# A change to a kernel

A Trainium2 kernel in Tile for eight cores. Each change is traced through the code before it is run; then its result is given, and at the end why.

## The inputs

From the reference program:

~~~python
kernel_name = 'mk_recurrent_d1_jaxref_r8_b968c3'
_drawn_inputs = setup_float32
def setup_float32(seed: int=0):
    np.random.seed(seed)
    _w = jnp.asarray
    def _L0_attn_setup():
        import jax, jax.numpy as jnp
        import numpy as np
        H, P, N, DM = (32, 64, 64, 128)
        DI = H * P
        TH = H * (N // 2)
        DPROJ = 2 * DI + 2 * N + H + TH + H
        def _rms(x, w, eps=1e-05):
            return x * jax.lax.rsqrt(jnp.mean(x * x, -1, keepdims=True) + eps) * w
        key = jax.random.key(0)
        ks = jax.random.split(key, 5)
        return {'u': jax.random.normal(ks[0], (2, 256, DM), jnp.float32), 'in_proj_w': jax.random.normal(ks[1], (DPROJ, DM), jnp.float32) * (1.0 / np.sqrt(DM)), 'dt_bias': jax.random.normal(ks[2], (H,), jnp.float32), 'A_log': jnp.log(jax.random.uniform(ks[3], (H,), jnp.float32, 1.0, 16.0)), 'D': jnp.ones((H,), jnp.float32), 'B_norm_w': jnp.ones((N,), jnp.float32), 'C_norm_w': jnp.ones((N,), jnp.float32), 'B_bias': jnp.ones((H, N), jnp.float32), 'C_bias': jnp.ones((H, N), jnp.float32), 'norm_w': jnp.ones((DI,), jnp.float32), 'out_proj_w': jax.random.normal(ks[4], (DM, DI), jnp.float32) * (1.0 / np.sqrt(DI))}
    _L0_attn_in = _L0_attn_setup()
    def _L0_ffn_setup():
        import jax, jax.numpy as jnp
        import numpy as np
        FP8_E4M3_MAX = 448.0
        def fake_quant_fp8(t):
            amax = jnp.max(jnp.abs(t))
            scale = FP8_E4M3_MAX / jnp.maximum(amax, 1e-12)
            q = (t * scale).astype(jnp.float8_e4m3fn).astype(jnp.float32)
            return q / scale
        key = jax.random.key(0)
        k1, k2, k3 = jax.random.split(key, 3)
        d_in, d_out = (128, 128)
        x = jax.random.normal(k1, (4, 1024, d_in), dtype=jnp.float32)
        weight = jax.random.normal(k2, (d_out, d_in), dtype=jnp.float32) * (1.0 / np.sqrt(d_in))
        bias = jax.random.normal(k3, (d_out,), dtype=jnp.float32) * 0.01
        return {'x': x, 'weight': weight, 'bias': bias}
    _L0_ffn_in = _L0_ffn_setup()
    _d = {'L0_attn_u': _L0_attn_in['u'], 'L0_attn_in_proj_w': _L0_attn_in['in_proj_w'], 'L0_attn_dt_bias': _L0_attn_in['dt_bias'], 'L0_attn_A_log': _L0_attn_in['A_log'], 'L0_attn_D': _L0_attn_in['D'], 'L0_attn_B_norm_w': _L0_attn_in['B_norm_w'], 'L0_attn_C_norm_w': _L0_attn_in['C_norm_w'], 'L0_attn_B_bias': _L0_attn_in['B_bias'], 'L0_attn_C_bias': _L0_attn_in['C_bias'], 'L0_attn_norm_w': _L0_attn_in['norm_w'], 'L0_attn_out_proj_w': _L0_attn_in['out_proj_w'], 'L0_ffn_weight': _L0_ffn_in['weight'], 'L0_ffn_bias': _L0_ffn_in['bias']}
    _x0 = _d['L0_attn_u']
    _d['L0_attn_u'] = jax.random.normal(jax.random.fold_in(jax.random.key(0), 1), (4, 1024, 128), dtype=_x0.dtype)
    del _x0
    return _d
def setup_float32(seed=0):
    import zlib
    import numpy as np
    out = dict(_drawn_inputs(seed))
    spreads = {'L0_attn_D': (1.0, 0.6),
     'L0_attn_B_norm_w': (1.0, 0.6),
     'L0_attn_C_norm_w': (1.0, 0.6),
     'L0_attn_B_bias': (1.0, 0.6),
     'L0_attn_C_bias': (1.0, 0.6),
     'L0_attn_norm_w': (1.0, 0.2)}
    factors = {'L0_ffn_bias': 8.0}
    for name, (base, spread) in spreads.items():
        noise = np.random.default_rng([zlib.crc32(name.encode()), seed]).standard_normal(out[name].shape)
        drawn = base * np.exp(spread * noise) if base else spread * noise
        out[name] = jnp.asarray(drawn.astype(out[name].dtype))
    for name, factor in factors.items():
        out[name] = (out[name] * factor).astype(out[name].dtype)
    return out
def setup_inputs():
    return {k: jnp.asarray(v).astype(jnp.bfloat16) for k, v in setup_float32(0).items()}
~~~

## The kernel

This version passes the check below.

~~~python
from contextlib import ExitStack
import numpy as np
import ml_dtypes
from concourse import mybir
import concourse.bass as bass
F = mybir.dt.float32
H = mybir.dt.bfloat16
H16 = mybir.dt.float16
I32 = mybir.dt.int32
A = mybir.AluOpType
AF = mybir.ActivationFunctionType
X = mybir.AxisListType.X
NCH = 8
MAGIC = float(1.5 * 2 ** 23)
TWO_PI = 6.2831845
INV_2PI = float(1.0 / (2.0 * np.pi))
def input_shard_spec():
    return {
        "L0_attn_dt_bias": ("hbm",),
        "L0_attn_A_log": ("hbm",),
        "L0_attn_D": ("hbm",),
        "L0_attn_B_bias": ("hbm", None),
        "L0_attn_C_bias": ("hbm", None),
        "L0_attn_norm_w": ("hbm",),
        "L0_attn_out_proj_w": (None, "hbm"),
    }
def _tables():
    bf = ml_dtypes.bfloat16
    i = np.arange(128)
    eye = np.eye(128)
    upper = (i[:, None] <= i[None, :]).astype(np.float64)
    um = np.concatenate([upper, np.ones((128, 384))], 1)
    q = i % 32
    z = np.zeros((128, 4, 128))
    for j in range(4):
        z[i, j, 32 * j + q] = 1.0
    neg = np.where(np.arange(32)[None, :] < q[:, None], -1e30, 0.0)
    sel = np.zeros((128, 4, 4, 32))
    for x in range(2):
        for v in range(2):
            for j in range(32):
                sel[x * 64 + v * 32 + j, 2 * x + v, :, j] = 1.0
    tb = np.concatenate([eye, um, z.reshape(128, 512), np.tile(neg, (1, 4)), sel.reshape(128, 512)], 1).astype(bf)
    tf = np.concatenate([upper, np.ones((128, 128)), eye], 1).astype(np.float32)
    rl = np.zeros((128, 10, 4, 128))
    for r in range(4):
        for j in range(12):
            rl[32 * r + 3 + j, 0:8, j % 4, :] = 1.0
        rl[32 * r:32 * r + 3, 8:10] = 1.0
        for j in range(3):
            rl[32 * r + 15 + j, 0:8, :, 32 * j:32 * j + 32] = -1e30
            rl[32 * r + 15 + j, 8:10, :, 32 * j + 32:] = 1.0
    half = (i // 32) % 2
    mk = np.stack([half == 0, half == 1], 1).astype(np.float32)
    tf = np.concatenate([tf, mk], 1).astype(np.float32)
    return tb, tf, rl.reshape(128, 10 * 512).astype(bf)
def kernel(tc, ins, outs):
    nc = tc.nc
    V, S, G, T = nc.vector, nc.scalar, nc.gpsimd, nc.tensor
    u = ins["L0_attn_u"]
    W = ins["L0_attn_in_proj_w"]
    out = outs[0]
    tb_np, tf_np, rl_np = _tables()
    pid = nc.sync.partition_id()
    hg = pid % 2
    bt = pid // 2
    with tc.sbuf_pool(name="k", bufs=1) as kp, \
            tc.sbuf_pool(name="kE", bufs=8) as kE, \
            tc.sbuf_pool(name="kA", bufs=8) as kA, \
            tc.tile_pool(name="dr", bufs=1, space=bass.MemoryType.DRAM) as dr, \
            tc.psum_pool(name="pg", bufs=3) as pg, \
            tc.psum_pool(name="pf", bufs=1) as pf, \
            tc.psum_pool(name="pq", bufs=4) as pq:
        def bank(name="bk"):
            return pg.tile([128, 512], F, name=name, tag="bk")
        def bank16():
            return pg.tile([128, 1024], H, name="bk16", tag="bk")
        def bankf():
            return pf.tile([128, 512], F, name="bf", tag="bf")
        def bankf16():
            return pf.tile([128, 1024], H, name="bf16", tag="bf")
        def bankq(name="bq"):
            return pq.tile([128, 512], F, name=name, tag="Sb")
        LNEXP = "natural_log_exp_and_others"
        SILU = "silu_and_others"
        Br = [kp.tile([128, 2, 2, 512], H, name=f"Br{g}") for g in range(4)]
        Cr = [kp.tile([128, 2, 2, 512], H, name=f"Cr{g}") for g in range(4)]
        base = {}
        right = ExitStack()
        early = ExitStack()
        order = ExitStack()
        with tc.sbuf_pool(name="ka", bufs=1) as ka:
            ka1 = early.enter_context(tc.sbuf_pool(name="ka1", bufs=1, side="right"))
            xt = kp.tile([128, 8, 128], H, name="xt")
            nc.sync.dma_start(out=xt[:], in_=u[bass.ds(bt, 1), :, :].rearrange("o (c p) d -> p (o c) d", p=128))
            tb = kp.tile([128, 1792], H, name="tb")
            nc.scalar.dma_start(out=tb[:], in_=nc.inline_tensor(tb_np, name="tb_const")[:, :])
            eye, UM, selr = tb[:, 0:128], tb[:, 128:640], tb[:, 1280:1792]
            zsel = tb[:, 640:1152].rearrange("p (j s) -> p j s", j=4)
            neg = tb[:, 1152:1280].rearrange("p (g t) -> p g t", g=4)
            hpi = kp.tile([128, 1], F, name="hpi")
            G.memset(hpi[:], float(np.pi / 2))
            mg = kp.tile([128, 1], F, name="mg")
            G.memset(mg[:], MAGIC)
            epst = kp.tile([128, 1], F, name="epst")
            G.memset(epst[:], 1e-5)
            ones = kp.tile([128, 512], H, name="ones")
            G.memset(ones[:], 1.0)
            wsm = ka1.tile([128, 2, 128], H, name="wsm")
            nc.sync.dma_start(out=wsm[:, 0, :], in_=W[4096:4224, :])
            wth = ka1.tile([128, 4, 128], H, name="wth")
            nc.sync.dma_start(out=wth[:], in_=W[bass.ds(hg * 512 + 4256, 512), :].rearrange("(q p) d -> p q d", p=128))
            nc.sync.dma_start(out=wsm[0:16, 1, :], in_=W[bass.ds(hg * 16 + 4224, 16), :])
            nc.sync.dma_start(out=wsm[16:32, 1, :], in_=W[bass.ds(hg * 16 + 5280, 16), :])
            bcw = kp.tile([128, 1], H, name="bcw")
            G.dma_start(out=bcw[0:64], in_=ins["L0_attn_B_norm_w"][:].unsqueeze(1))
            G.dma_start(out=bcw[64:128], in_=ins["L0_attn_C_norm_w"][:].unsqueeze(1))
            dtb = kp.tile([128, 16], H, name="dtb")
            G.dma_start(out=dtb[:], in_=ins["L0_attn_dt_bias"][:].partition_broadcast(128))
            alg = kp.tile([128, 16], H, name="alg")
            G.dma_start(out=alg[:], in_=ins["L0_attn_A_log"][:].partition_broadcast(128))
            bia = ka1.tile([8, 4, 64], H, name="bia")
            G.dma_start(out=bia[0:4], in_=ins["L0_attn_B_bias"][:, :].rearrange("(g m) n -> g m n", m=4))
            G.dma_start(out=bia[4:8], in_=ins["L0_attn_C_bias"][:, :].rearrange("(g m) n -> g m n", m=4))
            tf = kp.tile([128, 386], F, name="tf")
            nc.sync.dma_start(out=tf[:], in_=nc.inline_tensor(tf_np, name="tf_const")[:, :])
            U32, ones32, eye32, half = tf[:, 0:128], tf[:, 128:256], tf[:, 256:384], tf[:, 384:386]
            wf = ka.tile([128, 128], H, name="wf")
            nc.sync.dma_start(out=wf[:], in_=ins["L0_ffn_weight"][:, :])
            wx = ka.tile([128, 8, 128], H, name="wx")
            nc.sync.dma_start(out=wx[:], in_=W[bass.ds(hg * 1024 + 2048, 1024), :].rearrange("(q p) d -> p q d", p=128))
            wz = ka.tile([128, 8, 128], H, name="wz")
            nc.sync.dma_start(out=wz[:], in_=W[bass.ds(hg * 1024, 1024), :].rearrange("(q p) d -> p q d", p=128))
            RL = kp.tile([128, 10 * 512], H, name="RL")
            R, L = RL[:, 0:4096], RL[:, 4096:5120]
            nc.sync.dma_start(out=RL[:], in_=nc.inline_tensor(rl_np, name="rl_const")[:, :])
            bin_ = ka.tile([16, 2, 64], H, name="bin_")
            nc.sync.dma_start(out=bin_[:, 1, :], in_=ins["L0_attn_B_bias"][:, :])
            nc.sync.dma_start(out=bin_[:, 0, :], in_=ins["L0_attn_C_bias"][:, :])
            Db = kp.tile([128, 16], H, name="Db")
            G.dma_start(out=Db[:], in_=ins["L0_attn_D"][:].partition_broadcast(128))
            fb = kp.tile([128, 128], H, name="fb")
            G.dma_start(out=fb[:], in_=ins["L0_ffn_bias"][:].partition_broadcast(128))
            nwn = ka.tile([8, 128], H, name="nwn")
            nc.sync.dma_start(out=nwn[:], in_=ins["L0_attn_norm_w"][:].rearrange("(i r) -> i r", i=8))
            wo = ka.tile([128, 1024], H, name="wo")
            nc.sync.dma_start(out=wo[:], in_=ins["L0_attn_out_proj_w"][:, :])
            order.enter_context(tc.manual_schedule(engines={mybir.EngineType.Activation}))
            S.preload_act_table_set(LNEXP)
            st = ka1.tile([128, 8, 6], F, name="st")
            mv = ka1.tile([128, 8, 2], F, name="mv")
            for c in range(NCH):
                V.bn_stats(st[:, c, :], xt[:, c, :])
            for c in range(NCH):
                V.bn_aggr(mv[:, c, :], st[:, c, :])
            rstd = kp.tile([128, 8], F, name="rstd")
            S.activation(rstd[:], mv[:, :, 1], AF.Ln, bias=epst[:, 0:1])
            S.activation(rstd[:], rstd[:], AF.Exp, scale=-0.5)
            nmr = kp.tile([128, 8], F, name="nmr")
            V.scalar_tensor_tensor(nmr[:], mv[:, :, 0], -1.0, rstd[:], op0=A.mult, op1=A.mult)
            xn = ka1.tile([128, 8, 128], H, name="xn")
            for c in range(NCH):
                if c % 2 == 0:
                    V.tensor_scalar(xn[:, c, :], xt[:, c, :], rstd[:, c:c + 1], nmr[:, c:c + 1], op0=A.mult, op1=A.add)
                else:
                    S.activation(xn[:, c, :], xt[:, c, :], AF.Identity, scale=rstd[:, c:c + 1], bias=nmr[:, c:c + 1])
            def wT(name, src_list, cols, bank16=bank16, copy=None):
                dst = ka.tile([128, cols], H, name=name, tag="tmp1" if name == "xqT" else name)
                ps = bank16()
                o = 0
                for s_, n in src_list:
                    T.transpose(ps[:, o:o + n], s_, tb[0:n, 0:n])
                    o += n
                (copy or V.tensor_copy)(dst[:], ps[:, 0:cols])
                return dst
            wbcT = wT("wbcT", [(wsm[:, 0, :], 128), (wsm[0:32, 1, :], 32)], 160)
            wthT = wT("wthT", [(wth[:, i, :], 128) for i in range(4)], 512)
            xnT = ka.tile([128, 1026], H, name="xnT")
            G.memset(xnT[:, 1024:1026], 0.0)
            for h in range(2):
                ps = bank16()
                for i in range(4):
                    T.transpose(ps[:, i * 128:i * 128 + 128], xn[:, 4 * h + i, :], eye)
                V.tensor_copy(xnT[:, h * 512:h * 512 + 512], ps[:, 0:512])
            chi = ka.tile([128, 1024], H, name="chi")
            clo = ka.tile([128, 1024], H, name="clo")
            for h in range(2):
                ps = bankq()
                for c in range(4 * h):
                    T.matmul(ps[:], lhsT=xn[:, c, :], rhs=ones[:], start=(c == 0), stop=False)
                for i in range(4):
                    T.matmul(ps[:, i * 128:512], lhsT=xn[:, 4 * h + i, :], rhs=UM[:, 0:512 - 128 * i],
                             start=(h == 0 and i == 0), stop=(i == 3))
                sl = slice(h * 512, h * 512 + 512)
                S.activation(chi[:, sl], ps[:], AF.Copy, scale=INV_2PI)
                V.scalar_tensor_tensor(clo[:, sl], ps[:], INV_2PI, chi[:, sl], op0=A.mult, op1=A.subtract)
            bcwf = ka.tile([128, 1], F, name="bcwf")
            G.tensor_copy(bcwf[:], bcw[:])
            ms = ka1.tile([128, 8, 2], F, name="ms")
            Bn = ka1.tile([128, 8, 2, 64], H, name="Bn")
            pbc = []
            for h in range(2):
                ps = bank()
                pbc.append(ps)
                for i in range(4):
                    c = 4 * h + i
                    T.matmul(ps[:, i * 128:i * 128 + 128], lhsT=xnT[:, c * 128:c * 128 + 128], rhs=wbcT[:, 0:128], start=True, stop=True)
                sq = ka1.tile([128, 8, 64], F, name="sq")
                S.activation(sq[:].rearrange("p a n -> p (a n)"), ps[:], AF.Square, scale=0.125)
                V.tensor_reduce(ms[:, 4 * h:4 * h + 4, :].rearrange("p a b -> p (a b)"), sq[:], axis=X, op=A.add)
            S.activation(ms[:], ms[:], AF.Ln, bias=epst[:, 0:1])
            S.activation(ms[:], ms[:], AF.Exp, scale=-0.5)
            for h in range(2):
                V.tensor_tensor(Bn[:, 4 * h:4 * h + 4].rearrange("p c x n -> p (c x) n"),
                                pbc[h][:].rearrange("p (a n) -> p a n", n=64),
                                ms[:, 4 * h:4 * h + 4, :].rearrange("p a b -> p (a b)").unsqueeze(2).to_broadcast([128, 8, 64]), op=A.mult)
            bi2 = ka1.tile([8, 2, 4, 32], H, name="bi2")
            for v in range(2):
                G.tensor_copy(bi2[:, v], bia[:, :, v * 32:v * 32 + 32])
            bcol = kp.tile([128, 2, 8], F, name="bcol")
            ps = bank16()
            for v in range(2):
                T.transpose(ps[:, v * 8:v * 8 + 8], bi2[:, v].rearrange("p m j -> p (m j)"), tb[0:8, 0:8])
            V.tensor_copy(bcol[:].rearrange("p v a -> p (v a)"), ps[:, 0:16])
            BnT = ka.tile([128, 1024], H, name="BnT")
            for h in range(2):
                ps = bank16()
                for i in range(4):
                    T.transpose(ps[:, i * 128:i * 128 + 128], Bn[:, 4 * h + i].rearrange("p x n -> p (x n)"), eye)
                V.tensor_scalar(BnT[:, h * 512:h * 512 + 512], ps[:, 0:512], bcwf[:, 0:1], None, op0=A.mult)
            for x_ in range(2):
                for v in range(2):
                    base[x_, v] = kp.tile([128, 1024], H, name=f"base{x_}{v}")
            def base_half(h):
                for x_ in range(2):
                    for v in range(2):
                        ps = bank()
                        T.matmul(ps[:], lhsT=selr[:, (2 * x_ + v) * 128:(2 * x_ + v) * 128 + 128], rhs=BnT[:, h * 512:h * 512 + 512], start=True, stop=True)
                        (S.copy if h else V.tensor_copy)(base[x_, v][:, h * 512:h * 512 + 512], ps[:])
            early.close()
            kw, kw2, kt = (right.enter_context(tc.sbuf_pool(name=n_, bufs=b_, side="right", reuse_waits="tile")) for n_, b_ in (("kw", 1), ("kw2", 2), ("kt", 5)))
            trig, red, ecs = {}, {}, {}
            def reduce_angle(g, h):
                sl = slice(h * 512, h * 512 + 512)
                ps = bankq()
                T.matmul(ps[:], lhsT=wthT[:, g * 128:g * 128 + 128], rhs=chi[:, sl], start=True, stop=False)
                T.matmul(ps[:], lhsT=wthT[:, g * 128:g * 128 + 128], rhs=clo[:, sl], start=False, stop=True)
                rr = kw2.tile([128, 512], F, name="rr")
                S.activation(rr[:], ps[:], AF.Identity, bias=mg[:, 0:1])
                f = kA.tile([128, 512], H16, name="f", tag="Ec")
                V.scalar_tensor_tensor(f[:], rr[:], MAGIC, ps[:], op0=A.subtract, op1=A.subtract)
                fa = kA.tile([128, 512], H16, name="fa", tag="Ec")
                V.tensor_scalar(fa[:].bitcast(mybir.dt.int16), f[:].bitcast(mybir.dt.int16), 0x7FFF, None, op0=A.bitwise_and)
                red[g, h] = f, fa
            def sincos(g, h):
                f, fa = red[g, h]
                t = kt.tile([128, 2, 512], H, name="trig")
                S.activation(t[:, 1, :], f[:], AF.Sin, scale=-TWO_PI)
                S.activation(t[:, 0, :], fa[:], AF.Sin, scale=-TWO_PI, bias=hpi[:, 0:1])
                trig[g, h] = t
            def rope(g, h):
                sl = slice(h * 512, h * 512 + 512)
                t = trig[g, h]
                vb, t2 = {}, {}
                for x_ in range(2):
                    vb[x_] = kw2.tile([128, 2, 512], H, name=f"vb{x_}")
                    t2[x_] = kw2.tile([128, 2, 512], H, name=f"t2{x_}")
                for v in (1, 0):
                    V.tensor_scalar(vb[0][:, v, :], base[0, v][:, sl], bcol[:, v, g:g + 1], None, op0=A.add)
                G.tensor_tensor(t2[0][:, 0, :], vb[0][:, 1, :], t[:, 1, :], op=A.mult)
                for v in range(2):
                    V.tensor_scalar(vb[1][:, v, :], base[1, v][:, sl], bcol[:, v, 4 + g:5 + g], None, op0=A.add)
                V.tensor_tensor(t2[0][:, 1, :], vb[0][:, 1, :], t[:, 0, :], op=A.mult)
                for x_, dstp in ((1, Cr), (0, Br)):
                    d = dstp[g][:, h]
                    V.tensor_tensor(d, vb[x_][:, 0, :].unsqueeze(1).to_broadcast([128, 2, 512]), t[:], op=A.mult)
                    if x_ == 1:
                        for v in range(2):
                            V.tensor_tensor(t2[1][:, v, :], vb[1][:, 1, :], t[:, 1 - v, :], op=A.mult)
                    for v in range(2):
                        V.tensor_tensor(d[:, v, :], d[:, v, :], t2[x_][:, v, :], op=A.add if v else A.subtract)
            def decayed(g, h, kw, kw2):
                ecx = kw.tile([128, 4, 4, 32], H, name="ecx")
                G.tensor_copy(ecx[:], ecA[:, 4 * h:4 * h + 4, 4 * g:4 * g + 4].unsqueeze(3).to_broadcast([128, 4, 4, 32]))
                ps = bankq()
                for i in range(4):
                    T.matmul(ps[:, i * 128:i * 128 + 128], lhsT=ecx[:, i].rearrange("p m j -> p (m j)"), rhs=eye, start=True, stop=True)
                ec = kw2.tile([128, 512], H, name="ec")
                S.copy(ec[:], ps[:])
                G.tensor_tensor(Er[g][:, h], Cr[g][:, h], ec[:].unsqueeze(1).to_broadcast([128, 2, 512]), op=A.mult)
            def angles(h):
                reduce_angle(0, h)
                reduce_angle(1, h)
                S.preload_act_table_set(SILU)
                sincos(0, h)
                reduce_angle(2, h)
                sincos(1, h)
                reduce_angle(3, h)
                sincos(2, h)
                sincos(3, h)
            Er = [kp.tile([128, 2, 2, 512], H, name=f"Er{g}") for g in range(4)]
            angles(0)
            base_half(0)
            wzT = wT("wzT", [(wz[:, i, :], 128) for i in range(8)], 1024, copy=S.copy)
            wxT = wT("wxT", [(wx[:, i, :], 128) for i in range(8)], 1024, copy=S.copy)
            S.preload_act_table_set(LNEXP)
            Es = {}
            def decay(c):
                pss = [bankq() for m in range(4)]
                for m in range(4):
                    T.matmul(pss[m][:], lhsT=L[32 * m:32 * m + 18, c * 128:c * 128 + 128], rhs=R[32 * m:32 * m + 18, c * 512:c * 512 + 512], start=True, stop=False)
                for j in range(4):
                    for m in range(4):
                        T.matmul(pss[m][:].rearrange("p (g t) -> p g t", g=4)[:, :, 32 * j:32 * j + 32], lhsT=zsel[32 * m:32 * m + 32, j, :],
                                 rhs=neg[32 * m:32 * m + 32], start=False, stop=(j == 3))
                Ec = []
                for m in range(4):
                    e_ = (kA if c & 2 else kE).tile([128, 512], H, name="Ec", tag="Ec")
                    S.activation(e_[:], pss[m][:], AF.Exp)
                    Ec.append(e_)
                Es[c] = Ec
            psD = bank("psD")
            psDv = psD[:].rearrange("p (c k h) -> p c k h", k=4, h=16)
            for c in range(NCH):
                for sft in range(2):
                    T.matmul(psD[:, c * 64 + sft * 32:c * 64 + sft * 32 + 32],
                             lhsT=xnT[:, c * 128 + sft:c * 128 + sft + 128], rhs=wbcT[:, 128:160], start=True, stop=True)
            pv = psD[:].rearrange("p (a k h) -> p a k h", k=2, h=16)
            dtv = ka.tile([128, 16, 16], F, name="dtv")
            V.tensor_tensor(dtv[:], pv[:, :, 0, :], dtb[:].unsqueeze(1).to_broadcast([128, 16, 16]), op=A.add)
            na = ka.tile([128, 16, 16], F, name="na")
            V.scalar_tensor_tensor(na[:], dtv[:], -1.0, dtv[:], op0=A.mult, op1=A.min)
            S.activation(na[:], na[:], AF.Exp)
            el = ka.tile([128, 16, 16], F, name="el")
            S.activation(el[:], pv[:, :, 1, :], AF.Exp, scale=-1.0)
            S.activation(na[:], na[:], AF.Ln, bias=1.0)
            negA = ka.tile([128, 16], F, name="negA")
            S.activation(negA[:], alg[:], AF.Exp)
            V.tensor_scalar(negA[:], negA[:], -1.0, None, op0=A.mult)
            sp = ka.tile([128, 8, 2, 16], F, name="sp")
            V.scalar_tensor_tensor(sp[:].rearrange("p c k h -> p (c k) h"), dtv[:], 0.0, na[:], op0=A.max, op1=A.add)
            lam = ka.tile([128, 8, 2, 16], F, name="lam")
            lamv = lam[:].rearrange("p c k h -> p (c k) h")
            S.activation(el[:], el[:], AF.Ln, bias=1.0)
            S.activation(lamv, el[:], AF.Exp, scale=-1.0)
            a = ka.tile([128, 8, 16], F, name="a")
            V.tensor_tensor(a[:], sp[:, :, 0, :], negA[:].unsqueeze(1).to_broadcast([128, 8, 16]), op=A.mult)
            psC = bank("psC")
            av = a[:].rearrange("p c h -> p (c h)")
            T.matmul(psC[:, 0:128], lhsT=U32, rhs=av, start=True, stop=True)
            T.matmul(psC[:, 128:256], lhsT=ones32, rhs=av, start=True, stop=True)
            beta = ka.tile([128, 8, 16], F, name="beta")
            V.tensor_scalar(beta[:], lam[:, :, 1, :], -1.0, 1.0, op0=A.mult, op1=A.add)
            V.tensor_tensor(beta[:], beta[:], sp[:, :, 1, :], op=A.mult)
            gp = ka.tile([128, 8, 16], F, name="gp")
            V.tensor_tensor(gp[:], lam[:, :, 0, :], sp[:, :, 0, :], op=A.mult)
            V.tensor_tensor(gp[:], gp[:], beta[:], op=A.add)
            V.tensor_scalar(gp[:], gp[:], 1e-19, None, op0=A.max)
            S.activation(gp[:], gp[:], AF.Ln)
            pc = ka.tile([128, 2, 4, 8, 4], F, name="pc")
            nat = lambda ap: ap.rearrange("p (c g m) -> p c g m", c=8, g=4)
            perm = lambda ap: ap.rearrange("p m c g -> p c g m")
            V.tensor_copy(perm(pc[:, 0]), nat(psC[:, 0:128]))
            V.tensor_tensor(perm(pc[:, 1]), nat(gp[:].rearrange("p c h -> p (c h)")), perm(pc[:, 0]), op=A.subtract)
            wE = kp.tile([128, 128], F, name="wE")
            V.tensor_tensor(nat(wE[:]), nat(psC[:, 128:256]), perm(pc[:, 1]), op=A.add)
            S.activation(wE[:], wE[:], AF.Exp)
            ecA = kp.tile([128, 8, 16], H, name="ecA")
            S.activation(ecA[:].rearrange("p c h -> p (c h)"), psC[:, 0:128], AF.Exp)
            dec = kp.tile([128, 8, 4], F, name="dec")
            totv = psC[:, 128:256].rearrange("p (c g m) -> p c g m", c=8, g=4)
            for m in range(4):
                S.activation(dec[32 * m:32 * m + 32], totv[32 * m:32 * m + 32, :, :, m], AF.Exp)
            pcf = pc[:].rearrange("p a m c g -> p a (m c g)")
            pieces = [ka.tile([128, 2, 128], H, name=f"pc{i}") for i in range(3)]
            V.tensor_copy(pieces[0][:], pcf)
            V.tensor_tensor(pcf, pcf, pieces[0][:], op=A.subtract)
            V.tensor_copy(pieces[1][:], pcf)
            V.tensor_tensor(pieces[2][:], pcf, pieces[1][:], op=A.subtract)
            pT = ka.tile([128, 6, 128], H, name="pT")
            ps = bank16()
            for i in range(3):
                for j in range(2):
                    T.transpose(ps[:, (2 * i + j) * 128:(2 * i + j) * 128 + 128], pieces[i][:, j, :], eye)
            V.tensor_copy(pT[:].rearrange("p a t -> p (a t)"), ps[:, 0:768])
            scr = dr.tile([6, 128, 128], H, name="scr")
            nc.sync.dma_start(out=scr[:].rearrange("a q t -> q a t"), in_=pT[:])
            for r in range(4):
                nc.sync.dma_start(out=RL[32 * r:32 * r + 3, 0:4096], in_=scr[0:6:2, 32 * r:32 * r + 32, :].rearrange("a q t -> a (q t)"))
                for i in range(3):
                    nc.sync.dma_start(out=RL[32 * r + 3 + 4 * i:32 * r + 7 + 4 * i, 4096:5120].rearrange("g (o t) -> g o t", o=8),
                                      in_=scr[2 * i + 1, 32 * r:32 * r + 32, :].rearrange("(o g) t -> g o t", g=4))
            G.tensor_copy(bcwf[:], bcw[:])
            xq = ka.tile([128, 1024], F, name="xq")
            for c in range(NCH):
                G.tensor_scalar(xq[:, c * 128:c * 128 + 128], xt[:, c, :], rstd[:, c:c + 1], nmr[:, c:c + 1], op0=A.mult, op1=A.add)
            am = ka.tile([128, 2], F, name="am")
            V.tensor_reduce(am[:, 0:1], xq[:], axis=X, op=A.max, apply_absolute_value=True)
            V.tensor_reduce(am[:, 1:2], wf[:], axis=X, op=A.max, apply_absolute_value=True)
            amall = ka.tile([128, 8, 2], F, name="amall")
            with tc.collective(replica_groups=[list(range(8))], shared_outs=[amall[:]], sems=1) as cc:
                cc.remote_dma_broadcast_einops(amall[:], am[:], remote_sem=cc.sems[0], repeat="R p f -> S p R f")
                cc.wait_inc(cc.sems[0], 16, acquire=[amall[:]])
            base_half(1)
            am2 = ka.tile([128, 2], F, name="am2")
            V.tensor_reduce(am2[:], amall[:].rearrange("p r f -> p f r"), axis=X, op=A.max)
            ps = bankf()
            T.transpose(ps[0:2, 0:128], am2[:], eye32)
            am3 = ka.tile([2, 1], F, name="am3")
            V.tensor_reduce(am3[:], ps[0:2, 0:128], axis=X, op=A.max)
            V.tensor_scalar(am3[:], am3[:], 1e-12, None, op0=A.max)
            dg = ka.tile([2, 2], F, name="dg")
            V.tensor_scalar(dg[:], eye32[0:2, 0:2], am3[:, 0:1], None, op0=A.mult)
            T.matmul(ps[:, 256:258], lhsT=ones32[0:2, :], rhs=dg[:], start=True, stop=True)
            sc = ka.tile([128, 2], F, name="sc")
            V.reciprocal(sc[:], ps[:, 256:258])
            V.tensor_scalar(sc[:], sc[:], 448.0, None, op0=A.mult)
            isc = ka.tile([128, 1], F, name="isc")
            V.tensor_tensor(isc[:], sc[:, 0:1], sc[:, 1:2], op=A.mult)
            V.reciprocal(isc[:], isc[:])
            def quant(dst, src, scale, n):
                t = ka.tile([128, n], F, name="qt", tag="qt")
                E_ = G if n == 512 else V
                if n == 512:
                    S.activation(t[:], src, AF.Copy, scale=scale)
                else:
                    V.tensor_scalar(t[:], src, scale, None, op0=A.mult)
                ex = ka.tile([128, n], F, name="qe", tag="qe")
                V.tensor_scalar(ex[:].bitcast(I32), t[:].bitcast(I32), 0x7F800000, None, op0=A.bitwise_and)
                V.tensor_scalar(ex[:], ex[:], float(2.0 ** -6), float(1.5 * 2 ** 20), op0=A.max, op1=A.mult)
                E_.tensor_tensor(t[:], t[:], ex[:], op=A.add)
                E_.tensor_tensor(dst, t[:], ex[:], op=A.subtract)
            wq = ka.tile([128, 128], H, name="wq")
            quant(wq[:], wf[:], sc[:, 1:2], 128)
            wqT = wT("wqT", [(wq[:], 128)], 128, bankf16)
            xqb = ka.tile([128, 1024], H, name="xqb", tag="tmp0")
            for h in range(2):
                quant(xqb[:, h * 512:h * 512 + 512], xq[:, h * 512:h * 512 + 512], sc[:, 0:1], 512)
            xqT = wT("xqT", [(xqb[:, i * 128:i * 128 + 128], 128) for i in range(8)], 1024, bankf16)
            xs = kp.tile([128, 8, 16, 64], H, name="xs")
            def xchunk(c):
                for i in range(2):
                    ps = bank()
                    T.matmul(ps[:], lhsT=xnT[:, c * 128:c * 128 + 128], rhs=wxT[:, i * 512:i * 512 + 512], start=True, stop=True)
                    S.copy(xs[:, c, 8 * i:8 * i + 8, :].rearrange("p h q -> p (h q)"), ps[:])
            for c in range(6):
                xchunk(c)
            for c in range(2):
                decay(c)
                xchunk(c + 6)
            for g in range(4):
                rope(g, 0)
                decayed(g, 0, kw, kw2)
            gt = kp.tile([128, 8, 128], H, name="gt")
            for h in range(2):
                ps = bankf()
                for i in range(4):
                    c = 4 * h + i
                    T.matmul(ps[:, i * 128:i * 128 + 128], lhsT=xqT[:, c * 128:c * 128 + 128], rhs=wqT[:], start=True, stop=True)
                pre = ka.tile([128, 4, 128], F, name="pre", tag="qt")
                V.scalar_tensor_tensor(pre[:], ps[:].rearrange("p (c d) -> p c d", d=128), isc[:, 0:1],
                                       fb[:].unsqueeze(1).to_broadcast([128, 4, 128]), op0=A.mult, op1=A.add)
                eg = ka.tile([128, 4, 128], F, name="eg", tag="qe")
                S.activation(eg[:], pre[:], AF.Exp, scale=-1.0)
                S.activation(eg[:], eg[:], AF.Ln, bias=1.0)
                S.activation(eg[:], eg[:], AF.Exp, scale=-1.0)
                G.tensor_tensor(gt[:, 4 * h:4 * h + 4, :], pre[:], eg[:], op=A.mult)
            kb = ka.tile([128, 16], H, name="kb")
            ps = bankf16()
            T.transpose(ps[:, 0:16], bin_[:].rearrange("h x n -> h (x n)"), tb[0:16, 0:16])
            V.tensor_copy(kb[:], ps[:, 0:16])
            kk = ka.tile([16, 64], F, name="kk")
            V.tensor_tensor(kk[:], bin_[:, 0, :], bin_[:, 1, :], op=A.mult)
            kc = ka.tile([16, 1], F, name="kc")
            V.tensor_reduce(kc[:], kk[:], axis=X, op=A.add)
            kd = ka.tile([16, 16], F, name="kd")
            V.tensor_scalar(kd[:], eye32[0:16, 0:16], kc[:, 0:1], None, op0=A.mult)
            sel = ka.tile([128, 16], H, name="sel")
            V.memset(sel[:], 0.0)
            V.memset(sel[0:32], 1.0)
            pbt = []
            for v in range(2):
                t_ = ka.tile([128, 1024], H, name=f"pb{v}", tag=f"tmp{v}")
                G.tensor_tensor(t_[:], base[0, v][:], base[1, v][:], op=A.mult)
                pbt.append(t_)
            psB = bankf()
            for c in range(NCH):
                o = psB[:, c * 16:c * 16 + 16]
                sl = slice(c * 128, c * 128 + 128)
                T.matmul(o, lhsT=BnT[:, sl], rhs=kb[:], start=True, stop=False)
                for v in range(2):
                    T.matmul(o, lhsT=pbt[v][:, sl], rhs=sel[:], start=False, stop=False)
                T.matmul(o, lhsT=ones32[0:16, :], rhs=kd[:], start=False, stop=True)
            dp = kp.tile([128, 8, 16], F, name="dp")
            V.tensor_tensor(dp[:].rearrange("p c h -> p (c h)"), beta[:].rearrange("p c h -> p (c h)"), psB[:, 0:128], op=A.mult)
            V.tensor_tensor(dp[:], Db[:].unsqueeze(1).to_broadcast([128, 8, 16]), dp[:], op=A.subtract)
            sz = kp.tile([128, 2, 4, 1024], H, name="sz")
            def zhalf(h):
                sl = slice(h * 512, h * 512 + 512)
                for i in range(8):
                    ps = bankq()
                    T.matmul(ps[:], lhsT=wzT[:, i * 128:i * 128 + 128], rhs=xnT[:, sl], start=True, stop=True)
                    S.activation(sz[:, i % 2, i // 2, sl], ps[:], AF.Silu)
            angles(1)
            zhalf(0)
            zhalf(1)
            S.preload_act_table_set(LNEXP)
            decay(2)
            decay(3)
            order.close()
            for g in range(4):
                rope(g, 1)
            right.close()
            nw = ka.tile([128, 8], F, name="nw")
            ps = bankf16()
            T.transpose(ps[:, 0:8], nwn[:], tb[0:8, 0:8])
            V.tensor_copy(nw[:], ps[:, 0:8])
            woT = kp.tile([128, 8, 128], H, name="woT")
            ps = bankf16()
            for i in range(8):
                T.transpose(ps[:, i * 128:i * 128 + 128], wo[:, i * 128:i * 128 + 128], eye)
            V.tensor_tensor(woT[:], ps[:].rearrange("p (q d) -> p q d", d=128), nw[:].unsqueeze(2).to_broadcast([128, 8, 128]), op=A.mult)
        with tc.sbuf_pool(name="kc", bufs=2, reuse_waits="tile") as kc, tc.sbuf_pool(name="kc1", bufs=1, reuse_waits="tile") as kc1:
            Hb = [kc1.tile([128, 8, 2, 64], H, name=f"Hb{i}") for i in range(2)]
            piece = [(0, 2), (2, 2), (4, 3), (7, 1)]
            msg = kp.tile([128, 8, 130], H, name="msg")
            mall = kc1.tile([128, 8 * 4 * 130], H, name="mall")
            def slot(p):
                c0, n = piece[p]
                o = (c0 % 4) * 8 * 130
                return mall[:, o:o + n * 8 * 130]
            Bts, xws, xds, Mts, ygs = {}, {}, {}, {}, {}
            Hd = {}
            pe = mybir.EngineType.PE
            def weights(c):
                xd = xds[c] = kc.tile([128, 16, 64], H, name="xd")
                G.tensor_tensor(xd[:], xs[:, c], dp[:, c].unsqueeze(2).to_broadcast([128, 16, 64]), op=A.mult)
                if c < NCH - 1:
                    xw = xws[c] = kc.tile([128, 16, 64], H, name="xw")
                    V.tensor_tensor(xw[:], xs[:, c], wE[:, c * 16:c * 16 + 16].unsqueeze(2).to_broadcast([128, 16, 64]), op=A.mult)
            def b_token_major(c):
                h, hs = c // 4, slice((c % 4) * 128, (c % 4) * 128 + 128)
                pt = bankf16()
                for g in range(4):
                    for v in range(2):
                        T.transpose(pt[:, (2 * g + v) * 128:(2 * g + v) * 128 + 128], Br[g][:, h, v, hs], eye)
                Bt = Bts[c] = kc.tile([128, 4, 2, 128], H, name="Bt")
                S.copy(Bt[:].rearrange("p g v n -> p (g v n)"), pt[:])
            def scores(c):
                h, hs = c // 4, slice((c % 4) * 128, (c % 4) * 128 + 128)
                Sb = [bankq("Sb") for m in range(4)]
                for g in range(4):
                    for v in range(2):
                        for m in range(4):
                            T.matmul(Sb[m][:, g * 128:g * 128 + 128], lhsT=Br[g][32 * m:32 * m + 32, h, v, hs],
                                     rhs=Cr[g][32 * m:32 * m + 32, h, v, hs], start=(v == 0), stop=(v == 1))
                Mts[c] = []
                for m in range(4):
                    mt = kc.tile([128, 512], H, name=f"mt{m}")
                    V.tensor_tensor(mt[:], Sb[m][:], Es[c][m][:], op=A.mult)
                    Mts[c].append(mt)
            def states(c):
                Bt, xw = Bts[c], xws[c]
                dH = bank("dH")
                for g in range(4):
                    for v in range(2):
                        for m in range(4):
                            T.matmul(dH[32 * m:32 * m + 32, (2 * g + v) * 64:(2 * g + v) * 64 + 64], lhsT=Bt[:, g, v, 32 * m:32 * m + 32],
                                     rhs=xw[:, 4 * g + m, :], start=True, stop=True, tile_position=(0, 32 * m))
                Hd[c] = kc.tile([128, 4, 128], H, name="Hd")
                dHv = dH[:].rearrange("p (g n) -> p g n", g=4)
                if c == 0:
                    V.tensor_copy(Hd[c][:], dHv)
                else:
                    tmp = kc1.tile([128, 4, 128], F, name="tmp")
                    G.tensor_tensor(tmp[:], Hd[c - 1][:], dec[:, c, :].unsqueeze(2).to_broadcast([128, 4, 128]), op=A.mult)
                    V.tensor_tensor(Hd[c][:], dHv, tmp[:], op=A.add)
                for e in range(2):
                    S.activation(Hb[(c + 1) % 2][:, :, e, :], Hd[c][:].rearrange("p g (v n) -> p (g v) n", v=2), AF.Copy, scale=half[:, e:e + 1])
            def outputs(c):
                h, hs = c // 4, slice((c % 4) * 128, (c % 4) * 128 + 128)
                sl = slice(c * 128, c * 128 + 128)
                yg = kc.tile([128, 2, 4, 128], H, name="yg")
                y2 = kc1.tile([128, 2, 4, 128], H, name="y2")
                ygs[c] = yg, y2
                Y = [bank("Y") for k in range(2)]
                for k in range(2):
                    for g in range(4):
                        T.matmul(Y[k][:, g * 128:g * 128 + 128], lhsT=xds[c][:, 4 * g + 2 * k:4 * g + 2 * k + 2, :].rearrange("p e n -> p (e n)"),
                                 rhs=eye, start=(g == 0), stop=False)
                if c > 0:
                    for g in range(4):
                        for v in range(2):
                            for k in range(2):
                                T.matmul(Y[k][:, g * 128:g * 128 + 128],
                                         lhsT=Hb[c % 2][64 * k:64 * k + 64, 2 * g + v].rearrange("p e n -> p (e n)"),
                                         rhs=Er[g][64 * k:64 * k + 64, h, v, hs], start=False, stop=False)
                for k in range(2):
                    for g in range(4):
                        for e in range(2):
                            T.matmul(Y[k][64 * e:64 * e + 64, g * 128:g * 128 + 128], lhsT=xs[:, c, 4 * g + 2 * k + e, :],
                                     rhs=Mts[c][2 * k + e][:, g * 128:g * 128 + 128], start=False, stop=(g == 3))
                    V.tensor_tensor(yg[:, k], Y[k][:].rearrange("p (m t) -> p m t", t=128), sz[:, k, :, sl], op=A.mult)
                    S.activation(y2[:, k], yg[:, k], AF.Square)
            def project(c):
                yg, y2 = ygs[c]
                PO = bankf()
                for i in range(8):
                    T.matmul(PO[:, 0:128], lhsT=yg[:, i % 2, i // 2, :], rhs=woT[:, i, :], start=(i == 0), stop=False)
                for i in range(8):
                    T.matmul(PO[:, 128:129], lhsT=y2[:, i % 2, i // 2, :], rhs=ones[:, 0:1], start=False, stop=(i == 7))
                V.tensor_tensor(msg[:, c, 0:128], PO[:, 0:128], gt[:, c, :], op=A.mult)
                V.tensor_copy(msg[:, c, 128:129], PO[:, 128:129])
                V.tensor_tensor(msg[:, c, 129:130], PO[:, 128:129], msg[:, c, 128:129], op=A.subtract)
            def exchange(c, cc):
                p = next((p for p in range(4) if sum(piece[p]) == c + 1), None)
                if p is not None:
                    c0, n = piece[p]
                    cc.remote_dma_broadcast_einops(slot(p).rearrange("p (r f) -> p r f", r=8), msg[:, c0:c0 + n, :].rearrange("p c d -> p (c d)"),
                                                   remote_sem=cc.sems[p % 2], repeat="R p f -> S p R f")
                    cc.wait_inc(cc.sems[p % 2], 16, acquire=[slot(p)])
                    last = p == 3
                    E_ = V if last else G
                    xb = kc1.tile([128, 4, n, 128], H, name="xb", tag="xb", padded_shape=[128, 4, 3, 128])
                    for b in range(4):
                        nc.sync.dma_start(out=xb[:, b], in_=u[b, 128 * c0:128 * (c0 + n), :].rearrange("(j q) d -> q j d", q=128))
                    mv_ = slot(p).rearrange("p (b e c d) -> p b e c d", b=4, e=2, c=n)
                    rt = kc1.tile([128, 4, n], F, name=f"rt{n}")
                    r2 = kc1.tile([128, 4, n, 2], F, name=f"r2{n}")
                    V.tensor_tensor(r2[:], mv_[:, :, 0, :, 128:130], mv_[:, :, 1, :, 128:130], op=A.add)
                    V.tensor_tensor(rt[:], r2[:, :, :, 0], r2[:, :, :, 1], op=A.add)
                    S.activation(rt[:], rt[:], AF.Ln, scale=1.0 / 2048.0, bias=epst[:, 0:1])
                    S.activation(rt[:], rt[:], AF.Exp, scale=-0.5)
                    ob = kc1.tile([128, 4, n, 128], H, name="ob", tag="ob", padded_shape=[128, 4, 3, 128])
                    E_.tensor_tensor(ob[:], mv_[:, :, 0, :, 0:128], mv_[:, :, 1, :, 0:128], op=A.add)
                    if last:
                        for b in range(4):
                            V.scalar_tensor_tensor(ob[:, b, 0, :], ob[:, b, 0, :], rt[:, b, 0:1], xb[:, b, 0, :], op0=A.mult, op1=A.add)
                    else:
                        for b in range(4):
                            for j in range(n):
                                S.activation(ob[:, b, j, :], ob[:, b, j, :], AF.Copy, scale=rt[:, b, j:j + 1])
                        G.tensor_tensor(ob[:], ob[:], xb[:], op=A.add)
                    for b in range(4):
                        nc.sync.dma_start(out=out[b, 128 * c0:128 * (c0 + n), :].rearrange("(j q) d -> q j d", q=128), in_=ob[:, b])
            with tc.manual_schedule(engines={pe}):
                weights(0)
                b_token_major(0)
                scores(0)
                weights(1)
                b_token_major(1)
                cc = None
                block = ExitStack()
                for c in range(NCH):
                    if c + 1 < NCH:
                        scores(c + 1)
                    if c > 0:
                        project(c - 1)
                        exchange(c - 1, cc)
                    if c % 4 == 0:
                        block.close()
                        cc = block.enter_context(tc.collective(replica_groups=[list(range(8))], shared_outs=[mall[:]], sems=2))
                    if c + 1 < NCH:
                        states(c)
                    outputs(c)
                    if c + 2 < NCH:
                        weights(c + 2)
                    if c + 2 < NCH - 1:
                        b_token_major(c + 2)
                    if c == 0:
                        for g in range(4):
                            decayed(g, 1, kc1, kc)
                    if c < 4:
                        decay(c + 4)
                project(7)
                exchange(7, cc)
                block.close()
        right.close()
~~~

## The check

Each version is built for the chip and then run in the instruction-level simulator with its race detector on. The run must end, and the outputs must be finite and agree with the reference within bounds. A version can fail by a data race, a semaphore race, a deadlock, NaN or inf, wrong values, a read of memory that it has not written, or a refusal by the build. The simulator fills memory that was never written with NaN and refuses most reads of bytes that still belong to an earlier tile. Tile gives a tile its slot at its first write; tiles of one tag take their slots in the order in which the code first writes them, while other ready work may be reordered; a deadlock over slots is found when the kernel is built.

## Change 1, to the kernel above

~~~diff
--- before.py
+++ after.py
@@ -289,8 +289,6 @@
                 S.copy(ec[:], ps[:])
                 G.tensor_tensor(Er[g][:, h], Cr[g][:, h], ec[:].unsqueeze(1).to_broadcast([128, 2, 512]), op=A.mult)
             def angles(h):
-                reduce_angle(0, h)
-                reduce_angle(1, h)
                 S.preload_act_table_set(SILU)
                 sincos(0, h)
                 reduce_angle(2, h)
@@ -299,6 +297,8 @@
                 sincos(2, h)
                 sincos(3, h)
             Er = [kp.tile([128, 2, 2, 512], H, name=f"Er{g}") for g in range(4)]
+            reduce_angle(0, 0)
+            reduce_angle(1, 0)
             angles(0)
             base_half(0)
             wzT = wT("wzT", [(wz[:, i, :], 128) for i in range(8)], 1024, copy=S.copy)
@@ -421,10 +421,7 @@
             def quant(dst, src, scale, n):
                 t = ka.tile([128, n], F, name="qt", tag="qt")
                 E_ = G if n == 512 else V
-                if n == 512:
-                    S.activation(t[:], src, AF.Copy, scale=scale)
-                else:
-                    V.tensor_scalar(t[:], src, scale, None, op0=A.mult)
+                V.tensor_scalar(t[:], src, scale, None, op0=A.mult)
                 ex = ka.tile([128, n], F, name="qe", tag="qe")
                 V.tensor_scalar(ex[:].bitcast(I32), t[:].bitcast(I32), 0x7F800000, None, op0=A.bitwise_and)
                 V.tensor_scalar(ex[:], ex[:], float(2.0 ** -6), float(1.5 * 2 ** 20), op0=A.max, op1=A.mult)
@@ -443,28 +440,28 @@
                     ps = bank()
                     T.matmul(ps[:], lhsT=xnT[:, c * 128:c * 128 + 128], rhs=wxT[:, i * 512:i * 512 + 512], start=True, stop=True)
                     S.copy(xs[:, c, 8 * i:8 * i + 8, :].rearrange("p h q -> p (h q)"), ps[:])
-            for c in range(6):
+            for c in range(NCH):
                 xchunk(c)
-            for c in range(2):
-                decay(c)
-                xchunk(c + 6)
+            reduce_angle(0, 1)
+            reduce_angle(1, 1)
+            decay(0)
+            decay(1)
             for g in range(4):
                 rope(g, 0)
-                decayed(g, 0, kw, kw2)
-            gt = kp.tile([128, 8, 128], H, name="gt")
-            for h in range(2):
-                ps = bankf()
-                for i in range(4):
-                    c = 4 * h + i
-                    T.matmul(ps[:, i * 128:i * 128 + 128], lhsT=xqT[:, c * 128:c * 128 + 128], rhs=wqT[:], start=True, stop=True)
-                pre = ka.tile([128, 4, 128], F, name="pre", tag="qt")
-                V.scalar_tensor_tensor(pre[:], ps[:].rearrange("p (c d) -> p c d", d=128), isc[:, 0:1],
-                                       fb[:].unsqueeze(1).to_broadcast([128, 4, 128]), op0=A.mult, op1=A.add)
-                eg = ka.tile([128, 4, 128], F, name="eg", tag="qe")
-                S.activation(eg[:], pre[:], AF.Exp, scale=-1.0)
-                S.activation(eg[:], eg[:], AF.Ln, bias=1.0)
-                S.activation(eg[:], eg[:], AF.Exp, scale=-1.0)
-                G.tensor_tensor(gt[:, 4 * h:4 * h + 4, :], pre[:], eg[:], op=A.mult)
+            sz = kp.tile([128, 2, 4, 1024], H, name="sz")
+            def zhalf(h):
+                sl = slice(h * 512, h * 512 + 512)
+                for i in range(8):
+                    ps = bankq()
+                    T.matmul(ps[:], lhsT=wzT[:, i * 128:i * 128 + 128], rhs=xnT[:, sl], start=True, stop=True)
+                    S.activation(sz[:, i % 2, i // 2, sl], ps[:], AF.Silu)
+            angles(1)
+            zhalf(0)
+            zhalf(1)
+            S.preload_act_table_set(LNEXP)
+            decay(2)
+            decay(3)
+            order.close()
             kb = ka.tile([128, 16], H, name="kb")
             ps = bankf16()
             T.transpose(ps[:, 0:16], bin_[:].rearrange("h x n -> h (x n)"), tb[0:16, 0:16])
@@ -494,22 +491,23 @@
             dp = kp.tile([128, 8, 16], F, name="dp")
             V.tensor_tensor(dp[:].rearrange("p c h -> p (c h)"), beta[:].rearrange("p c h -> p (c h)"), psB[:, 0:128], op=A.mult)
             V.tensor_tensor(dp[:], Db[:].unsqueeze(1).to_broadcast([128, 8, 16]), dp[:], op=A.subtract)
-            sz = kp.tile([128, 2, 4, 1024], H, name="sz")
-            def zhalf(h):
-                sl = slice(h * 512, h * 512 + 512)
-                for i in range(8):
-                    ps = bankq()
-                    T.matmul(ps[:], lhsT=wzT[:, i * 128:i * 128 + 128], rhs=xnT[:, sl], start=True, stop=True)
-                    S.activation(sz[:, i % 2, i // 2, sl], ps[:], AF.Silu)
-            angles(1)
-            zhalf(0)
-            zhalf(1)
-            S.preload_act_table_set(LNEXP)
-            decay(2)
-            decay(3)
-            order.close()
+            gt = kp.tile([128, 8, 128], H, name="gt")
+            for h in range(2):
+                ps = bankf()
+                for i in range(4):
+                    c = 4 * h + i
+                    T.matmul(ps[:, i * 128:i * 128 + 128], lhsT=xqT[:, c * 128:c * 128 + 128], rhs=wqT[:], start=True, stop=True)
+                pre = ka.tile([128, 4, 128], F, name="pre", tag="qt")
+                V.scalar_tensor_tensor(pre[:], ps[:].rearrange("p (c d) -> p c d", d=128), isc[:, 0:1],
+                                       fb[:].unsqueeze(1).to_broadcast([128, 4, 128]), op0=A.mult, op1=A.add)
+                eg = ka.tile([128, 4, 128], F, name="eg", tag="qe")
+                S.activation(eg[:], pre[:], AF.Exp, scale=-1.0)
+                S.activation(eg[:], eg[:], AF.Ln, bias=1.0)
+                S.activation(eg[:], eg[:], AF.Exp, scale=-1.0)
+                G.tensor_tensor(gt[:, 4 * h:4 * h + 4, :], pre[:], eg[:], op=A.mult)
             for g in range(4):
                 rope(g, 1)
+                decayed(g, 0, kw, kw2)
             right.close()
             nw = ka.tile([128, 8], F, name="nw")
             ps = bankf16()
~~~

### Trace

1. The hunks, in the diff's order.
   - `angles(h)` loses `reduce_angle(0, h)` and `reduce_angle(1, h)`. For h=0 they are issued just before `angles(0)`. Touched: `bankq` (tag "Sb", 4 slots), `rr` (2 slots), `f`/`fa` (kA tag "Ec", 8 slots).
   - `quant` computes `t` on Vector for both sizes, not on Activation for n=512.
   - The xchunk loop covers all 8 chunks, then come `reduce_angle(0, 1)`, `reduce_angle(1, 1)`, `decay(0)`, `decay(1)`.
   - `decayed(g, 0, kw, kw2)` leaves the first rope loop for the second one, after each `rope(g, 1)`.
   - `sz`, `zhalf`, `angles(1)`, the SILU/LNEXP switch, `decay(2)`, `decay(3)` and `order.close()` move up, ahead of `kb`.
   - The `gt` block moves from before `kb` to after `dp`. Touched: `bankf` (tag "bf", 1 slot), `qt`, `qe`, and reads of `xqT` and `wqT`.

2. Split of `angles`. For h=0 the issue order is reduce 0, reduce 1, preload, sincos 0, reduce 2, sincos 1, reduce 3, sincos 2, sincos 3, exactly as before. For h=1 the first two reduces come before `decay(0)`, so `red[0,1]` and `red[1,1]` exist before `sincos(0, 1)` and `sincos(1, 1)` read them. In kA the "Ec" first writes are 8 tiles for h=0, 8 for h=1, then 4 each for `decay(2)` and `decay(3)`, and later 4 each for `decay(6)` and `decay(7)`. The h=0 tiles are last read by `sincos(g, 0)`, all earlier on Activation. `decay(0)` and `decay(1)` take kE because `c & 2` is 0, which fills its 8 slots. No cycle in this pool.

3. `quant` on Vector. For n=512, `t` is fp32 in SBUF, `src` is a slice of `xq`, and `scale` is `sc[:, 0:1]`, a [128,1] fp32 operand. This is the form the n=128 call already has, legal on Vector with SBUF operands. `sc` is written before either call. This one is sound.

4. Can `sincos(1, 1)` wait for ever on a trig slot? kt has 5: h=0 takes 4, `sincos(0, 1)` the fifth, and `sincos(1, 1)` needs `rope(0, 0)` finished. That rope runs on Vector and GpSimd with `base`, `bcol`, `vb`, `t2` and `trig[0,0]`; `base_half(0)` is copied on Vector. Nothing there needs a later Activation instruction, and `decayed` no longer stands between. The four ropes for h=0 each free one trig slot, which covers `sincos(1..3, 1)`. Closed.

5. Does the moved `decayed(g, 0)` find its data? It reads `ecA` (written in the decay preparation) and `Cr[g][:, 0]` (from `rope(g, 0)`), and writes `Er[g][:, 0]`, first read in `outputs`. It still runs before `right.close()`, so `kw` and `kw2` are open. Its `bankq` comes after the ones of `decay(3)` in the "Sb" order, and those are released by Exp reads. No harm found.

6. `gt` after `kb`: which slots do its inputs hold? In `wT` the destination is `ka.tile([128, cols], H, name=name, tag="tmp1" if name == "xqT" else name)`, so `xqT` sits in tag "tmp1" of `ka`, which has bufs=1. The other tile of that tag comes from `t_ = ka.tile([128, 1024], H, name=f"pb{v}", tag=f"tmp{v}")` with v=1. Before the change both `gt` trips had read `xqT` ahead of that line. Now `pbt[1]` is first written while `xqT` still has readers to come: `T.matmul(ps[:, i * 128:i * 128 + 128], lhsT=xqT[:, c * 128:c * 128 + 128], rhs=wqT[:], ...)`, c=0 to 7. A tile's release depends on all its accessors, so `G.tensor_tensor(t_[:], base[0, 1][:], base[1, 1][:], op=A.mult)` must wait for all eight of these matmuls.

7. Can those eight matmuls run ahead of it? Their operands `xqT` and `wqT` are ready, so data does not hold them. Their destination is `ps = bankf()`, tag "bf" in `pf`, bufs=1. From the bank for `wqT` through `gt`, the order of "bf" first writes in the code is now: the bank for `wqT`, the bank for `xqT`, the `kb` transpose bank, `psB`, `gt` h=0, `gt` h=1. Tiles of one tag are first written in code order, so the `gt` h=0 bank follows `psB` and needs the release of `psB`.

8. When is `psB` released? After its last reader, `V.tensor_tensor(dp[:]..., psB[:, 0:128], op=A.mult)`, which reads the columns of all eight chunks. Chunk c=0 writes columns 0 to 15 by `BnT` with `kb`, then `pbt[0][:, sl]`, then `pbt[1][:, sl]`, then `ones32`; c=4 writes columns 64 to 79 and c=7 columns 112 to 127 likewise. Every chunk has a matmul with `pbt[1]` as the stationary operand, so none of the 128 columns is complete before `pbt[1]` is written.

9. The circle: `pbt[1]` needs the tmp1 slot, held by `xqT`. `xqT` is released after the `gt` matmuls. The first `gt` matmul needs the one "bf" slot, held by `psB`. `psB` is released after matmuls that read `pbt[1]`. Is there a spare slot anywhere? `ka` is opened with `bufs=1`, `pf` with `bufs=1`, and neither tile call gives another count. Could `gt` take "bf" before `psB`? The tag order forbids it; in the old code that was the order, and it is what let the circle stay open.

10. Other places of the same move. `pbt[0]` shares tmp0 with `xqb`, whose only readers are the `xqT` transposes, all earlier, so that slot frees. `pre` and `eg` share `qt` and `qe` with the quant tiles, which are finished. `gt` is still written before `project` reads it. `beta`, `Db` and `kd` are written ahead of their use for `dp`. These add no further fault.

11. Weighing: steps 2 to 5 close, and step 10 adds nothing. The circle over the single tmp1 slot and the single "bf" bank does not depend on timing, since both orders are fixed by the code. It should be met while slots are assigned, before any value is computed, so the forecast is a deadlock found at the build.

Verdict before the run: it deadlocks (chance of passing: 3 in 100).

### Result

The version deadlocked.

~~~text
concourse.bass_interp.DeadlockException: Deadlock detected!
Tile pb1_949 (needed by I-950, InstTensorTensor from kernel.py::481) is waiting for a slot of tag 'tmp1' of pool 'ka' (bufs=1); all of that tag's slots are held by xqT_574.
Tile bf_988 (needed by I-989, InstMatmult from kernel.py::499) is waiting for a slot of tag 'bf' (without tag= or offset=, a tile's tag is its name) of pool 'pf' (bufs=1); all of that tag's slots are held by bf_951.
If the tiles on a line above must be live at the same time, raise bufs= for their tag or give some of them another tag.
Core 0, ins I-954, InstMatmult from kernel.py::489 deadlocked waiting for instruction I-950, InstTensorTensor from kernel.py::481 to complete in instruction I-954
Core 0, ins I-955, InstMatmult from kernel.py::490 deadlocked waiting for instruction I-954, InstMatmult from kernel.py::489 to start in instruction I-955
Core 0, ins I-956, InstMatmult from kernel.py::487 deadlocked waiting for instruction I-955, InstMatmult from kernel.py::490 to start in instruction I-956
Core 0, ins I-957, InstMatmult from kernel.py::489 deadlocked waiting for instruction I-955, InstMatmult from kernel.py::490 to start in instruction I-957
Core 0, ins I-957, InstMatmult from kernel.py::489 deadlocked waiting for instruction I-956, InstMatmult from kernel.py::487 to start in instruction I-957
Core 0, ins I-958, InstMatmult from kernel.py::489 deadlocked waiting for instruction I-950, InstTensorTensor from kernel.py::481 to complete in instruction I-958
Core 0, ins I-958, InstMatmult from kernel.py::489 deadlocked waiting for instruction I-955, InstMatmult from kernel.py::490 to start in instruction I-958
Core 0, ins I-958, InstMatmult from kernel.py::489 deadlocked waiting for instruction I-957, InstMatmult from kernel.py::489 to start in instruction I-958
Core 0, ins I-959, InstMatmult from kernel.py::490 deadlocked waiting for instruction I-955, InstMatmult from kernel.py::490 to start in instruction I-959
[cut]
~~~

## Trying a fix

Step 9 names this circle. pb1_949 wants tmp1, held by xqT_574; bf_988, the bank of the first gt matmul I-989, wants "bf", held by bf_951, which is psB; I-954 waits for I-950, the write of pb1. Placing gt ahead of kb, still after order.close(), breaks it without new space.

~~~diff
--- before.py
+++ after.py
@@ -463,4 +463,18 @@
             decay(3)
             order.close()
+            gt = kp.tile([128, 8, 128], H, name="gt")
+            for h in range(2):
+                ps = bankf()
+                for i in range(4):
+                    c = 4 * h + i
+                    T.matmul(ps[:, i * 128:i * 128 + 128], lhsT=xqT[:, c * 128:c * 128 + 128], rhs=wqT[:], start=True, stop=True)
+                pre = ka.tile([128, 4, 128], F, name="pre", tag="qt")
+                V.scalar_tensor_tensor(pre[:], ps[:].rearrange("p (c d) -> p c d", d=128), isc[:, 0:1],
+                                       fb[:].unsqueeze(1).to_broadcast([128, 4, 128]), op0=A.mult, op1=A.add)
+                eg = ka.tile([128, 4, 128], F, name="eg", tag="qe")
+                S.activation(eg[:], pre[:], AF.Exp, scale=-1.0)
+                S.activation(eg[:], eg[:], AF.Ln, bias=1.0)
+                S.activation(eg[:], eg[:], AF.Exp, scale=-1.0)
+                G.tensor_tensor(gt[:, 4 * h:4 * h + 4, :], pre[:], eg[:], op=A.mult)
             kb = ka.tile([128, 16], H, name="kb")
             ps = bankf16()
@@ -492,18 +506,4 @@
             V.tensor_tensor(dp[:].rearrange("p c h -> p (c h)"), beta[:].rearrange("p c h -> p (c h)"), psB[:, 0:128], op=A.mult)
             V.tensor_tensor(dp[:], Db[:].unsqueeze(1).to_broadcast([128, 8, 16]), dp[:], op=A.subtract)
-            gt = kp.tile([128, 8, 128], H, name="gt")
-            for h in range(2):
-                ps = bankf()
-                for i in range(4):
-                    c = 4 * h + i
-                    T.matmul(ps[:, i * 128:i * 128 + 128], lhsT=xqT[:, c * 128:c * 128 + 128], rhs=wqT[:], start=True, stop=True)
-                pre = ka.tile([128, 4, 128], F, name="pre", tag="qt")
-                V.scalar_tensor_tensor(pre[:], ps[:].rearrange("p (c d) -> p c d", d=128), isc[:, 0:1],
-                                       fb[:].unsqueeze(1).to_broadcast([128, 4, 128]), op0=A.mult, op1=A.add)
-                eg = ka.tile([128, 4, 128], F, name="eg", tag="qe")
-                S.activation(eg[:], pre[:], AF.Exp, scale=-1.0)
-                S.activation(eg[:], eg[:], AF.Ln, bias=1.0)
-                S.activation(eg[:], eg[:], AF.Exp, scale=-1.0)
-                G.tensor_tensor(gt[:, 4 * h:4 * h + 4, :], pre[:], eg[:], op=A.mult)
             for g in range(4):
                 rope(g, 1)
~~~

Both gt banks now precede kb and psB in tag "bf", so the eight matmuls read xqT and free tmp1 before psB needs pb1. Tile sizes and counts stay the same. The qt and qe slots come free from quant. A second fault could still hide in the moved decayed calls or the changed Activation order, but their Sb, Ec and trig slots are released by earlier work. Chance of passing: 88 in 100.

The patched version passed the check.

The patched version passes, so the circle is gone and no second fault showed in the check; it was not run on a chip. The patch cures the fault and keeps the rest of the change. It gives up only the place of `gt` after `dp`: `psB` now waits for both `gt` banks. Another place to mend is the tag "tmp1" in `wT`: a tag of its own for `xqT` would cost space in `ka`; no run tested that.

## Why change 1 failed

The rule that decides the case is that tiles of one tag are first written in code order, which the text under the check states; with `bufs=1`, each such write also waits until every accessor of the tile before it is done. In the kernel before the change, both `gt` trips stood ahead of `kb`, `psB` and the `pb` tiles, and that order alone protected these lines.

On a chip. The build stops while the instructions are being ordered, so no program exists and nothing reaches a chip.

The trace in hindsight. The forecast was right. Steps 6 to 9 decided it, and they hold.

Recounted: eight `gt` matmuls in two banks of four; six "bf" tiles from the bank for `wqT` through `gt`; `psB` columns 0 to 15, 64 to 79 and 112 to 127 for c=0, 4 and 7. All agree.

The pass of the patched version, which keeps the split `angles`, the Vector `quant` and the later `decayed`, bears out for the simulator that steps 2 to 5 found no fault there.

To carry over. When a block is moved past the first write of another tile, list for each tag whose slots can all be held which tiles still have accesses to come, and check whether the waits for slots and for data close a circle; here over tmp1 in `ka` and "bf" in `pf`, each with one slot.
